# A change to a kernel

A Trainium2 kernel in raw Bass. Each change is traced through the code before it is run; then its result is given, and at the end why.

## The inputs

From the reference program:

~~~python
kernel_name = 'mk_flamingo_gated_d4_seqx_r4_d1a5c8'
~~~

The reference program's inputs, by name, type and shape:

~~~text
x: float32 [2, 1024, 256]
ctx_1024: float32 [2, 64, 256]
fside_BxS2_0: float32 [2, 64]
mask_BxSxS2_ik1: int32 [2, 1024, 64]
g_xattn: float32 [4]
g_ffn: float32 [4]
L0_xattn_Wq: float32 [256, 256]
L0_xattn_Wk: float32 [256, 256]
L0_xattn_Wv: float32 [256, 256]
L0_xattn_Wo: float32 [256, 256]
L0_ffn_Wg: float32 [8, 256]
L0_ffn_W1: float32 [8, 256, 1024]
L0_ffn_b1: float32 [8, 1024]
L0_ffn_W2: float32 [8, 1024, 256]
L0_ffn_b2: float32 [8, 256]
L1_xattn_Wq: float32 [256, 256]
L1_xattn_Wk: float32 [256, 256]
L1_xattn_Wv: float32 [256, 256]
L1_xattn_Wo: float32 [256, 256]
L1_ffn_ln1_w: float32 [256]
L1_ffn_ln2_w: float32 [256]
L1_ffn_Wq: float32 [256, 256]
L1_ffn_bq: float32 [256]
L1_ffn_Wk: float32 [256, 64]
L1_ffn_bk: float32 [64]
L1_ffn_Wv: float32 [256, 64]
L1_ffn_bv: float32 [64]
L1_ffn_qn_w: float32 [16]
L1_ffn_kn_w: float32 [16]
L1_ffn_Wg: float32 [16, 16]
L1_ffn_bg: float32 [16]
L1_ffn_Wo: float32 [256, 256]
L1_ffn_bo: float32 [256]
L1_ffn_Wr: float32 [256, 8]
L1_ffn_br: float32 [8]
L1_ffn_W1: float32 [8, 256, 1024]
L1_ffn_b1: float32 [8, 1024]
L1_ffn_W2: float32 [8, 512, 256]
L1_ffn_b2: float32 [8, 256]
L2_xattn_Wq: float32 [256, 256]
L2_xattn_bq: float32 [256]
L2_xattn_Wk: float32 [256, 256]
L2_xattn_bk: float32 [256]
L2_xattn_Wv: float32 [256, 256]
L2_xattn_bv: float32 [256]
L2_ffn_weight_q: int8 [256, 256]
L2_ffn_weight_scale: float32 [256]
L2_ffn_bias: float32 [256]
L3_xattn_ln_media_w: float32 [256]
L3_xattn_ln_media_b: float32 [256]
L3_xattn_ln_lat_w: float32 [256]
L3_xattn_ln_lat_b: float32 [256]
L3_xattn_Wq: float32 [256, 512]
L3_xattn_Wk: float32 [256, 512]
L3_xattn_Wv: float32 [256, 512]
L3_xattn_Wout: float32 [512, 256]
L3_ffn_gate_w: float32 [16, 256]
L3_ffn_w1: float32 [16, 128, 256]
L3_ffn_w2: float32 [16, 256, 128]
L3_ffn_sfc1: float32 [512, 256]
L3_ffn_sfc2: float32 [512, 256]
L3_ffn_sfc3: float32 [256, 512]
~~~

## The kernel

This version passes the check below. Parts that the changes do not touch are left out, as marked.

~~~python
from contextlib import ExitStack
import numpy as np
import concourse.bass as bass
from concourse import mybir
ALU = mybir.AluOpType
ACT = mybir.ActivationFunctionType
AX = mybir.AxisListType
F32 = mybir.dt.float32
F32R = mybir.dt.float32r
BF16 = mybir.dt.bfloat16
I32 = mybir.dt.int32
U32 = mybir.dt.uint32
I8 = mybir.dt.int8
NT = 16
# ... lines 15 to 30 left out
NSML = _layout(SML, [
# ... lines 32 to 37 left out
        self.sem, self.n = sem, 0
def settle(e, own, ins):
    own.n += 1
    ins.then_inc(own.sem, 1)
    e.wait_ge(own.sem, own.n)
def bc(ap, axis, n):
    v = ap.unsqueeze(axis)
    shape = list(v.shape)
    shape[axis] = n
    return v.broadcast_to(shape)
# ... lines 48 to 55 left out
def schedule3():
    out = []
    for u in range(138):
        now = []
        g1, g3, g2 = ([g for g in range(16) if 16 * (4 * (g // 8) + 3) + 4 * (g % 8 // 2) + 10 + g % 2 + j == u]
                      for j in (0, 2, 1))
        if 2 <= u < 130:
            now += [("turn", u - 2, 0), ("turn", u - 2, 1)]
        if 1 <= u < 129:
            now.append(("weigh", u - 1, 0))
        if u < 128:
            now.append(("score", u, 0))
        now += [("out1", g, 0) for g in g1]
        for n in range(64):
            if u in (2 * n + 5, 2 * n + 6):
                now.append(("value", n, u - 2 * n - 5))
        now += [("out3", g, 0) for g in g3]
        if 2 <= u < 130 and u % 2:
            now.append(("turn", u - 2, 2))
        now += [("out2", g, 0) for g in g2]
        if u % 4 == 3 and 2 <= (u + 5) // 4 < 32:
            now.append(("pq", (u + 5) // 4, 0))
        if u % 4 == 2 and (u + 2) // 4 < 32:
            now.append(("ctx", (u + 2) // 4, 0))
        if u < 112:
            now += [("pk", u // 16 + 1, c) for c in range(3) if u % 16 == (3, 4, 7)[c]]
            now += [("pv", u // 16 + 1, c) for c in range(3) if u % 16 == (8, 11, 12)[c]]
        out.append(now)
    return out
def banks3():
    bank, before, held = {}, {}, {}
    def take(step, b):
        bank[step], before[step] = b, held.get(b)
        held[b] = step
    for c in range(3):
        take(("pk", 0, c), c)
    for G in range(2):
        take(("pq", G, 0), 3 + G)
    for c in range(3):
        take(("pv", 0, c), c)
    n = 0
    for step in [("ctx", 0, 0)] + [s for now in schedule3() for s in now]:
        if step[0] not in ("weigh", "score", "value"):
            take(step, (4, 5, 7)[n % 3])
            n += 1
    return bank, before
def build(nc, d, out):
    with ExitStack() as ctx:
# ... lines 104 to 106 left out
        psum = ctx.enter_context(nc.psum_tensor("psum", [128, 8, 512], F32))
        def sem(name):
            return ctx.enter_context(nc.semaphore(name))
# ... lines 110 to 117 left out
        def view(off, *dims, mem=arena):
            n = int(np.prod(dims))
            v = mem[:, off:off + n]
            if len(dims) == 1:
                return v
            names = "abcdef"[:len(dims)]
            return v.rearrange(f"p ({' '.join(names)}) -> p {' '.join(names)}",
                               **{k: s for k, s in zip(names, dims)})
        def rview(off, *dims):
            return view(off, *dims, mem=rounded)
        X = view(0, NT, 256)
        XN = view(4096, NT, 256)
        oXT, oAW, oW, oR, oC = 8192, 12288, 16384, 32768, 49152
        XT = view(oXT, 2, 2048)
# ... lines 132 to 134 left out
        oCTX = oS + NSML
        ctxT = view(oCTX, 2, 128)
        oT = oCTX + 256
# ... lines 138 to 142 left out
        MS = view(oT + 176, NT)
        TG = view(oT + 192, 8)
        NBD = view(oT + 201, 1)
# ... lines 146 to 150 left out
        ident, ones = cst("ident"), cst("ones")
        xn = lambda t: XN[:, t, :]
        xs = lambda t: X[:, t, :]
# ... lines 154 to 158 left out
        s_x, s_bn, s_rs, s_xn = sem("x_tile"), sem("bn_stats"), sem("rstd"), sem("xn_tile")
        s_tp, s_xt = sem("turned"), sem("xt_cols")
        def mm(e, o, l, r, start, stop):
            return e.matmul(o, l, r, start=start, stop=stop, skip_group_check=True)
        def dve_stats(e, t, src=xs):
            settle(e, dve, e.bn_stats(ST[:, t, :], src(t)))
            e.bn_aggr(MV[:, t, :], ST[:, t, :]).then_inc(s_bn, 1)
        def pool_rstd(e, n, t, eps=1e-5, scale=1.0):
            e.wait_ge(s_bn, n)
            settle(e, pool, e.tensor_scalar(VE[:, t:t + 1], MV[:, t, 1:2], scale, eps, ALU.mult, ALU.add))
            e.tensor_tensor(RS[:, t:t + 1], VE[:, t:t + 1], cst("nhalf")[:, 0:1], ALU.pow).then_inc(s_rs, 1)
        def dve_norm(e, n, t, src=xs):
# ... lines 171 to 179 left out
        def pe_turn(e, r, i, need, src=xn):
# ... lines 181 to 245 left out
        VP = view(oR + 6144, 2, 8, 34)
# ... lines 247 to 249 left out
        SMS = [[view(oR + 7520 + 64 * b + 8 * i, 8) for i in range(3)] for b in range(2)]
        RC = view(oR + 7544, 2, 16)
        ON = view(oXT, 2, 256)
# ... lines 253 to 255 left out
        SXA = view(oR + 8192, 2, 1024)
# ... lines 257 to 263 left out
        s_kv, s_kb, s_vp, s_vz = sem("kv_prod"), sem("kb_ready"), sem("vp_ready"), sem("vp_blank")
        s_qp, s_q = sem("q_prod"), sem("q_ready")
        s_sc, s_mx, s_sb, s_ex = sem("scores"), sem("maxima"), sem("shifted"), sem("exps")
        s_vs, s_te, s_ea, s_ed = sem("v_scaled"), sem("e_turned"), sem("e_kept_a"), sem("e_kept_d")
        s_pv, s_on, s_to, s_ot, s_wo = sem("values"), sem("o_normed"), sem("o_turned"), sem("o_kept"), sem("o_prod")
# ... lines 269 to 388 left out
        def pe_weigh0(e, p):
# ... lines 390 to 394 left out
            for c in range(2):
                for i in range(2):
                    q = 2 * (p % 4) + i
                    rows = slice(32 * (q % 4), 32 * (q % 4) + 32)
# ... lines 399 to 408 left out
        def act_weigh0(e, n):
            b, q = n // 8, n % 8
            e.wait_ge(s_mx, n + 1)
            e.activation(ETS[b][:, q, :].rearrange("p (a n) -> p a n", a=2), scores0(n), ACT.Exp,
                         bias=SMS[b][0][:, q:q + 1], accum_out=SMS[b][1][:, q:q + 1]).then_inc(s_ex, 1)
# ... lines 414 to 535 left out
        def dve_xattn(e, L):
# ... lines 537 to 540 left out
            for i in range(NT + 5):
# ... lines 542 to 544 left out
                if 0 <= t < NT:
                    bk = 2 * (t % 2)
                    sv = SXA[:, t % 2, :].rearrange("p (h l) -> p h l", h=16)
# ... lines 548 to 573 left out
        def pool_xattn(e, L):
            pool_heads(e, L)
            lag = 5 if L == 1 else 3
            for i in range(1, NT + lag):
                t = i - 1
                if t < NT:
                    sv = SXA[:, t % 2, :].rearrange("p (h l) -> p h l", h=16)
# ... lines 581 to 776 left out
        def act_rows(e, x):
            for j in range(3):
                src, hi, lo = rows_parts(j)
                e.wait_ge(s_tu, 3 * x + j + 1)
                act_hi(e, hi, src, s_xpa)
        def dve_rows(e, x):
            for j in range(3):
                src, hi, lo = rows_parts(j)
                e.wait_ge(s_xpa, 3 * x + j + 1)
                dve_lo(e, lo, src, hi, s_xpd)
        def act_ffn0(e):
# ... lines 788 to 799 left out
            for x in range(8):
                for f in range(8):
# ... lines 802 to 805 left out
                    e.activation(hf.rearrange("p (c n) -> p c n", c=2), psum[:, bk:bk + 2, 0:270], ACT.Gelu,
                                 bias=sml("b1c")[:, 8 * x + f:8 * x + f + 1]).then_inc(s_gelu, 1)
# ... lines 808 to 1023 left out
        def pe_qk_turn(e, t):
            bq, bk, pq, pk = turned1(t)
# ... lines 1026 to 1034 left out
        def turned1(t):
            bq, bk = 2 + 2 * (t % 2), 6 + t % 2
            pq = psum[0:96, bq:bq + 2, :].rearrange("p a n -> p (a n)").bitcast(BF16).rearrange("p (h n) -> p h n", h=16)
            pk = psum[0:96, bk, 0:256].bitcast(BF16).rearrange("p (h n) -> p h n", h=4)
# ... lines 1039 to 1068 left out
        def pe_ffn1(e):
# ... lines 1070 to 1114 left out
            def turn(j):
# ... lines 1116 to 1173 left out
        def act_ffn1(e):
# ... lines 1175 to 1208 left out
            for u in range(len(UNITS) + 8):
                if u < len(UNITS):
                    b, j, qc, kt = UNITS[u]
                    n = 512 * (qc + 1) - max(512 * qc, 128 * kt)
                    for h in range(2):
# ... lines 1214 to 1217 left out
                        e.activation(PT[:, u % 3, 2 * h:2 * h + 2, 0:n], psum[:, bk:bk + 2, 0:n], ACT.Exp,
                                     bias=NBD[:, 0:1]).then_inc(s_ae, 1)
# ... lines 1220 to 1223 left out
            for t in range(NT):
# ... lines 1225 to 1227 left out
                e.activation(view(o + 12288 + 256 * (t % 2), 256), xn(t), ACT.Square,
                             accum_out=MS[:, t:t + 1]).then_inc(s_sm, 1)
# ... lines 1230 to 1233 left out
            def keep(j):
# ... lines 1235 to 1237 left out
                for k in range(2):
                    m = e.activation(f1_XGT[:, j % 2, k, :], psum[:, 0, 128 * k:128 * k + 128], ACT.Copy,
                                     scale=sml("ln2c")[:, k:k + 1])
# ... lines 1241 to 1448 left out
        m_CN = view(oW + 14848, 256)
# ... lines 1450 to 1470 left out
        def dve_mid(e):
# ... lines 1472 to 1487 left out
            for i in range(NT + 8):
# ... lines 1489 to 1515 left out
                if 0 <= t < NT:
                    pv = psum[:, 4, 0:272].rearrange("p (q n) -> p q n", q=8)
# ... lines 1518 to 1520 left out
                    e.tensor_tensor(m_ON[:, t % 2, :].rearrange("p (q h c) -> p q h c", q=8, h=2),
                                    pv[:, :, 0:32].rearrange("p q (h c) -> p q h c", h=2), bc(rc, 3, 16),
                                    ALU.mult).then_inc(s_on, 1)
                    e.wait_ge(s_on, PVB[2] + t + 1)
                    e.scalar_tensor_tensor(out=xs(t), in0=m_ON[:, t % 2, :], scalar=TG[:, 2:3], in1=xs(t), op0=ALU.mult,
                                           op1=ALU.add).then_inc(s_x, 1)
                    e.wait_ge(s_x, 64 + after2(t))
                    dve_stats(e, t)
                t = i
                if t < NT:
# ... lines 1531 to 1535 left out
                    e.tensor_scalar(MX[:, t % 2, :], MX[:, t % 2, :], NEG * 1e-10, None, ALU.max).then_inc(s_mx, 1)
        def pool_mid(e):
# ... lines 1538 to 1543 left out
            pool_rstd(e, 65, 15)
            pool_heads(e, 2)
            for t in range(4, NT + 4):
                if t < NT:
                    if t >= 8:
                        e.wait_ge(s_x, 48 + t - 7)
                    pool_gather(e, yb1, f1_SLI, t, m_G[:, t % 8, :], t % 8)
                pool_rstd(e, 65 + t - 3, t - 4)
            for i in range(NT + 7):
                t = i - 6
                if 0 <= t < NT:
                    pool_rstd(e, 81 + after8(t), t, 1e-10, 1.0 + 1e-5)
# ... lines 1556 to 1560 left out
                if 0 <= t < NT:
                    pool_rstd(e, 81 + after2(t), t)
                t = i
                if t < NT:
                    sv = SXA[:, t % 2, :].rearrange("p (h l) -> p h l", h=16)
                    e.wait_ge(s_mx, 32 + t + 1)
                    e.tensor_tensor(sv, sv, bc(MX[:, t % 2, :], 2, 64), ALU.subtract).then_inc(s_sb, 1)
        def pe_turn6(e, i):
            pt = psum[:, 7, :].rearrange("p (t k q) -> p t k q", t=2, k=2)
            e.wait_ge(s_xn, 81 + after8(2 * i + 1))
            if i:
                e.wait_ge(s_xt, 48 + i)
            for t in range(2):
                for k in range(2):
                    m = e.transpose(pt[:, t, k, :], xn(2 * i + t)[:, 128 * k:128 * k + 128], ident)
            m.then_inc(s_tp, 1)
        def act_turn6(e, i):
            pt = psum[:, 7, :].rearrange("p (t k q) -> p t k q", t=2, k=2)
            ov = XT[:, :, 256 * i:256 * i + 256].rearrange("p k (t q) -> p t k q", t=2)
            e.wait_ge(s_tp, 48 + i + 1)
            for k in range(2):
                m = e.activation(ov[:, :, k, :], pt[:, :, k, :], ACT.Identity, bias=sml("lbc")[:, k:k + 1],
                                 scale=sml("lwc")[:, k:k + 1])
            m.then_inc(s_xt, 1)
        def pe_mid(e):
# ... lines 1586 to 1588 left out
            e.wait_ge(s_xt, 48)
            for i in range(NT + 9):
                t = i
                if t < NT:
                    e.wait_ge(s_scp, t) if t else e.wait_ge(s_vp, 3)
                    for k in range(2):
                        mm(e, psum[:, k, :], qT[:, k, 128 * t:128 * t + 128], KB[:, k, t // 8, :], True, False)
                        m = mm(e, psum[:, k, :].rearrange("p (h l) -> p h l", h=8), idb, bc(m_AM[:, t, :], 1, 8), False, True)
                    m.then_inc(s_sc, 1)
# ... lines 1598 to 1606 left out
                if 0 <= t < NT:
                    e.wait_ge(s_ex, 32 + t + 1)
                    if t:
                        e.wait_ge(s_ea, 16 + t)
                    for q in range(8):
                        m = e.transpose(psum[:, 2 + q // 4, 128 * (q % 4):128 * (q % 4) + 128],
                                        EXA[:, t % 2, 128 * q:128 * q + 128], ident)
                    m.then_inc(s_te, 1)
                t = i - 3
                if 0 <= t < NT:
                    e.wait_ge(s_ea, 16 + t + 1)
                    if t:
                        e.wait_ge(s_on, PVB[2] + t)
                    for q in range(8):
                        m = mm(e, psum[:, 4, 34 * q:34 * q + 34], EV[:, t % 2, q, :], VP[:, t // 8, q, :], True, True)
                    m.then_inc(s_pv, 1)
# ... lines 1623 to 1633 left out
        def act_mid(e):
            act_heads(e, 2)
            e.wait_ge(s_mk, 2)
            for i in range(NT + 9):
                t = i
                if t < NT:
                    e.wait_ge(s_sc, 32 + t + 1)
                    if t >= 2:
                        e.wait_ge(s_ex, 32 + t - 1)
                    e.activation(SXA[:, t % 2, :], psum[:, 0:2, :].rearrange("p a n -> p (a n)"), ACT.Copy).then_inc(s_scp, 1)
                t = i - 1
                if 0 <= t < NT:
                    e.wait_ge(s_sb, 16 + t + 1)
                    if t >= 2:
                        e.wait_ge(s_te, 32 + t - 1)
                    e.activation(EXA[:, t % 2, :], SXA[:, t % 2, :], ACT.Exp).then_inc(s_ex, 1)
                t = i - 2
                if 0 <= t < NT:
                    e.wait_ge(s_te, 32 + t + 1)
                    if t >= 2:
                        e.wait_ge(s_pv, PVB[2] + t - 1)
                    e.activation(EV[:, t % 2].rearrange("p q n -> p (q n)"), psum[:, 2:4, :].rearrange("p a n -> p (a n)"),
                                 ACT.Copy).then_inc(s_ea, 1)
                t = i - 4
                if 0 <= t < NT:
                    e.wait_ge(s_q1, t + 1)
                    if t >= 3:
                        e.wait_ge(s_qtu, t - 2)
                    e.activation(m_QH[:, t % 3, :], m_Q1[:, t % 3, :], ACT.Identity, bias=NMAG).then_inc(s_qh, 1)
                    e.wait_ge(s_qtu, t + 1)
                    if t >= 3:
                        e.wait_ge(s_qm, t - 2)
                    e.activation(m_QTT[:, t % 3].rearrange("p k n -> p (k n)"), psum[:, 5, 0:128].bitcast(BF16),
                                 ACT.Copy).then_inc(s_qk, 1)
# ... lines 1668 to 1948 stand in the diff
            e.wait_ge(s_xn, 65)
            for k in range(2):
                m = e.transpose(psum[:, 5, 128 * k:128 * k + 128], x3_CN[:, 128 * k:128 * k + 128], ident)
            m.then_inc(s_tp, 1)
# ... lines 1953 to 1960 stand in the diff
                m = e.activation(x3_CT[:, k, :], psum[:, 5, 128 * k:128 * k + 128], ACT.Identity,
# ... lines 1962 to 1991 stand in the diff
        f3_w = o + 8192
        f3_Lg, f3_W12 = view(f3_w + 3200, NT, 16), view(f3_w + 3456, 2, NT)
        f3_GW = view(oT + 378, 16)
        f3_SLOT, f3_SLI = view(f3_w + 3488, 32), view(f3_w + 3520, 32).bitcast(U32)
        f3_S1 = view(f3_w + 3600, 2, 512)
        f3_q = f3_w + 4624
        f3_XG, f3_XGT, f3_H = view(f3_q, 4, 256), view(f3_q + 1024, 3, 2, 128), view(f3_q + 1792, 2, 128)
        f3_HTT, f3_Y, f3_SGM = view(f3_q + 2048, 2, 128), view(f3_q + 2304, 3, 256), view(f3_q + 3072, 2, 128)
        f3_G = view(oW + 4096, 8, 256)
        s_sg, s_hs = sem("shared_gate"), sem("shared_h")
        RIN3, ROUT3 = (320, 304, 0, 0), (416, 384, 208)
        def sp_ffn3(e):
            def load(j):
                if j >= 4:
                    e.wait_ge(s_bt, 23 + j - 3)
                e.dma_start(f3_XG[:, j % 4, :], xb3[128 * j:128 * j + 128, :]).then_inc(s_rin[j % 4], 16)
            e.wait_ge(s_sct[2], 16 * 32)
            for j in range(4):
                load(j)
# ... lines 2011 to 2017 left out
        def pe_shared(e, c):
            for f in range(4):
                n = 4 * c + f
                b1 = 2 * (n % 2) + 2
                e.wait_ge(s_xt, 57 + 2 * c + 2)
                if n >= 2:
                    e.wait_ge(s_hs, n - 1)
                for i, w in enumerate((f3_F1, f3_F2)):
                    for k in range(2):
                        m = mm(e, psum[:, b1 + i, :], w[:, k, 128 * f:128 * f + 128], XT[:, k, 512 * c:512 * c + 512],
# ... lines 2028 to 2042 left out
        def dve_shared(e, c):
            for f in range(4):
                n = 4 * c + f
                sv, b1 = f3_S1[:, n % 2, :], 2 * (n % 2) + 2
                e.wait_ge(s_sg, n + 1)
                settle(e, dve, e.tensor_tensor(sv, psum[:, b1, :], sv, ALU.mult))
                e.wait_ge(s_up, 64 + 2 * n + 2)
                e.tensor_tensor(f3_HS[:, f, 512 * c:512 * c + 512], psum[:, b1 + 1, :], sv, ALU.mult).then_inc(s_hs, 1)
            for t in range(4 * c, 4 * c + 4):
                e.wait_ge(s_dn, 40 + t + 1)
                e.scalar_tensor_tensor(out=xs(t), in0=psum[:, 6 + t % 2, 0:256], scalar=TG[:, 7:8], in1=xs(t), op0=ALU.mult,
                                       op1=ALU.add).then_inc(s_yd, 1)
        def pe_ffn3(e):
# ... lines 2056 to 2062 left out
            def turn(j):
# ... lines 2064 to 2066 left out
                for k in range(2):
                    m = e.transpose(psum[:, j % 2, 128 * k:128 * k + 128], f3_XG[:, j % 4, 128 * k:128 * k + 128], ident)
# ... lines 2069 to 2078 left out
            def lift(j):
# ... lines 2080 to 2082 left out
                e.transpose(psum[:, 4 + j % 2, 0:128], f3_H[:, j % 2, :], ident).then_inc(s_bl, 1)
# ... lines 2084 to 2090 left out
            turn(0)
            turn(1)
            e.wait_ge(s_wm, 192)
            for j in range(NB3 + 2):
                if j < NB3:
                    up(j)
                if j + 2 < NB3:
                    turn(j + 2)
# ... lines 2099 to 2107 left out
        def act_ffn3(e):
# ... lines 2109 to 2111 left out
            e.activation(f3_GW, f3_GW, ACT.Exp).then_inc(s_ge, 1)
            for c in range(2):
                act_shared(e, c)
            def keep(j):
# ... lines 2116 to 2118 left out
                e.activation(f3_XGT[:, j % 3, :, :].rearrange("p k n -> p (k n)"), psum[:, j % 2, 0:256],
                             ACT.Copy).then_inc(s_bx, 1)
# ... lines 2121 to 2210 left out
        def _(e):
# ... lines 2212 to 2226 left out
        def _(e):
# ... lines 2228 to 2242 left out
        def _(e):
# ... lines 2244 to 2258 left out
        def _(e):
# ... lines 2260 to 2274 left out
        def _(e):
# ... lines 2276 to 2311 left out
def lay_out(i):
    f = lambda n: np.asarray(i[n])
    tok = lambda a: np.ascontiguousarray(a.reshape(16, 128, -1).transpose(1, 0, 2))
    rows = lambda a, k: np.ascontiguousarray(a.reshape(k, 128, -1).transpose(1, 0, 2))
    a = {"cst": constants(), "x": tok(f("x"))}
    ctx = f("ctx_1024").reshape(128, 256)
# ... lines 2318 to 2393 left out
~~~

## The check

Each version is built for the chip and then run in the instruction-level simulator with its race detector on. The run must end, and the outputs must be finite and agree with the reference within bounds. A version can fail by a data race, a semaphore race, a deadlock, NaN or inf, wrong values, a read of memory that it has not written, or a refusal by the build. The simulator fills memory that was never written with NaN and refuses most reads of bytes that still belong to an earlier tile.

## Change 1, to the kernel above

~~~diff
--- before.py
+++ after.py
@@ -1668,281 +1668,224 @@
                 if i >= 9 and i % 2:
                     act_turn6(e, (i - 9) // 2)
         x3_WQ, x3_WK, x3_WV = view(oW, 2, 512), view(oW + 1024, 2, 512), view(oW + 2048, 2, 512)
-        x3_WO = view(oW + 3072, 4, 256)
-        x3_KS, x3_VS = rview(o, 2, 2, 1088), rview(o + 4352, 2, 18, 128)
-        x3_OE, x3_P, x3_CN = view(o + 8960, 4, 1024), view(o + 13056, 3, 1088), m_CN
-        x3_QS = [rview(a, 2, 2, 256) for a in (oAW, oAW + 1024)]
-        x3_PT = [rview(oW + 4096 + 4096 * i, 2, 8, 256) for i in range(3)]
-        x3_PC = [rview(4096 + 512 + 512 * i, 2, 1, 256) for i in range(3)]
-        x3_CS, x3_CT, x3_LO = view(4096, 2, 256), view(oCTX, 2, 128), view(4096 + 3328, 2, 256)
-        x3_ON, x3_OTT = view(oAW + 2048, 2, 512), view(oAW + 3072, 4, 128)
-        x3_MXC = view(oAW + 3584, 128)
-        x3_NM, x3_SM, x3_SC = (view(oAW + 3584 + 128 * i, NT, 8) for i in range(1, 4))
-        N8 = view(oT + 200, 1)
-        STEPS3 = schedule3()
-        BANK3, BEFORE3 = banks3()
-        KV3 = [("pk", 0, c) for c in range(3)] + [("pv", 0, c) for c in range(3)] \
-            + [s for now in STEPS3 for s in now if s[0] in ("pk", "pv")]
-        KV3_AT = {s: n + 1 for n, s in enumerate(KV3)}
-        KV3_KEPT = {s: sum(2 if x[0] == "pk" else 1 for x in KV3[:n + 1]) for n, s in enumerate(KV3)}
-        s_kvh, s_kvl, s_ql, s_qc = sem("kv_high"), sem("kv_low"), sem("q_low_part"), sem("q_doubled")
-        s_cx, s_cm, s_cs = sem("ctx_scores"), sem("ctx_maxima"), sem("ctx_kept")
-        s_lo, s_oe, s_to1 = sem("value_low"), sem("value_sum"), sem("oe_turned")
-        def unit3(u):
-            c, h, t = u // 4 % 4, u // 2 % 2, u % 2
-            return u // 64, u // 16 % 4, c, 2 * (u // 16 % 4) + h, 2 * c + t
-        def turn3_at(u, g):
-            return 5 * (u // 2) + (2 * (u % 2) + g if g < 2 else 4) + 1
-        def kv3_src(pr, c):
-            b = pr // 4
-            return XT[:, :, 1024 * b + 512 * c:1024 * b + 512 * c + 512] if c < 2 else x3_CT[:, :, 64 * b:64 * b + 64]
-        def k3_parts(pr, c, a):
-            n = 512 if c < 2 else 64
-            return [x3_KS[64 * i:64 * i + 64, pr % 2, a, 512 * c:512 * c + n] for i in (a, 1 - a)]
-        def v3_parts(pr, c):
-            rows, n = (128, 8) if c < 2 else (64, 2)
-            w = x3_VS[0:rows, pr % 2, 8 * c:8 * c + n, :]
-            src = psum[0:rows, BANK3["pv", pr, c], 0:64 * n].rearrange("p (x d) -> p x d", d=64)
-            return src, w[:, :, 0:64], w[:, :, 64:128]
-        def q3_first(G, part, a):
-            return x3_QS[G % 2][64 * a:64 * a + 64, part, a, :]
-        def q3_second(G, part, a):
-            return x3_QS[G % 2][64 * (1 - a):64 * (1 - a) + 64, part, a, :]
-        def turn3_dst(u, g):
-            n, t = divmod(u, 2)
-            if g < 2:
-                return (psum[:, BANK3["turn", u, g], :].rearrange("p (i n) -> p i n", n=128),
-                        x3_PT[n % 3][:, :, 4 * g:4 * g + 4, 128 * t:128 * t + 128])
-            return psum[0:64, BANK3["turn", u, g], 0:256], x3_PC[n % 3][0:64, :, 0, :]
-        def places3(u):
-            b, p, c, h, t = unit3(u)
-            bk = 2 * (u % 2)
-            sv = psum[:, bk:bk + 2, :].rearrange("p a n -> p (a n)")
-            return 8 * b + t, h, sv, x3_NM[:, 8 * b + t, h:h + 1]
-        def value3_at(n):
-            b, p, c, h, _ = unit3(2 * n)
-            return b, p, c, h, x3_OE[64 * (n % 2):64 * (n % 2) + 64, p, 256 * c:256 * c + 256], x3_LO[0:64, n % 2, :]
-        def pe_bank3(e, step):
-            s = BEFORE3[step]
-            if s is None:
+        x3_WO, x3_CN, x3_CT = view(oW + 3072, 4, 256), m_CN, view(oCTX, 2, 128)
+        x3_OE = view(4096, 4, 1024)
+        x3_QF, x3_QR = view(oAW, 3, 512), rview(oAW + 1536, 3, 512)
+        x3_MR, x3_ONE = rview(oAW + 3072, 512), rview(oAW + 3584, 128)
+        x3_KF, x3_KR, x3_VF = view(o, 2, 1088), rview(o + 2176, 2, 1088), view(o + 4352, 2, 9, 128)
+        x3_P, x3_AC = view(o + 6656, 4, 2, 512), view(o + 10752, 2, 2, 512)
+        x3_SM, x3_RC = view(o + 12800, 512), view(o + 13312, 512)
+        x3_MX, x3_M1, x3_NM = view(o + 13824, 4, 2, 3), view(o + 13848, 4, 2), view(o + 13856, 4, 65)
+        s_mi, s_mo, s_kr = sem("side_made"), sem("side_kept"), sem("side_rounded")
+        s_am, s_ar = sem("rough_scores"), sem("rough_maxima")
+        s_pa, s_oc = sem("keys_summed"), sem("values_kept")
+        FIRST3 = [("k", 0, 0), ("k", 0, 1), ("k", 0, 2), ("q", 0, 0), ("v", 0, 0), ("v", 0, 1), ("v", 0, 2), ("q", 1, 0),
+                  ("m", 0, 0)]
+        def side3(G, j):
+            n = G // 2
+            if j == 1 and G:
+                return ("s", G - 1, 0)
+            if j == 2 and G + 2 < 16:
+                return ("q", G + 2, 0)
+            if 3 <= j <= 5 and n + 1 < 8:
+                return ("v" if G % 2 else "k", n + 1, j - 3)
+            if 6 <= j <= 7 and G >= 7 and (G - 1) // 2 % 4 == 3:
+                return ("o", G - 1, j - 6)
+            if j == 8 and G + 1 < 16:
+                return ("m", G + 1, 0)
+            return None
+        SIDE3 = FIRST3 + [side3(G, j) for G in range(16) for j in range(9) if side3(G, j)] + [("s", 15, 0), ("o", 15, 0),
+                                                                                               ("o", 15, 1)]
+        SIDE3_AT = {s: i for i, s in enumerate(SIDE3)}
+        SIDE3_KEPT = {s: sum(x[0] != "o" for x in SIDE3[:i + 1]) for i, s in enumerate(SIDE3)}
+        SIDE3_ROUNDED = {s: sum(x[0] in "kq" for x in SIDE3[:i + 1]) for i, s in enumerate(SIDE3)}
+        def block3(G):
+            return G // 8, G // 2 % 4, G % 2
+        def tiles3(G, i):
+            t = 8 * (G // 8) + 4 * (G % 2) + 2 * i
+            return t, t + 1
+        def side_bank3(s):
+            i = SIDE3_AT[s]
+            return i if i < 8 else 7
+        def pe_side3(e, s):
+            kind, a, c = s
+            i, bk = SIDE3_AT[s], side_bank3(s)
+            if i >= 8:
+                was = SIDE3[i - 1]
+                e.wait_ge(s_x, 96 + SIDE_OUT3[was]) if was[0] == "o" else e.wait_ge(s_mo, SIDE3_KEPT[was])
+            if kind == "k":
+                b, p, n = a // 4, a % 4, 512 if c < 2 else 64
+                src = XT[:, :, 1024 * b + 512 * c:1024 * b + 512 * c + 512] if c < 2 else x3_CT[:, :, 64 * b:64 * b + 64]
+                for k in range(2):
+                    m = mm(e, psum[:, bk, 0:n], x3_WK[:, k, 128 * p:128 * p + 128], src[:, k, :], k == 0, k == 1)
+            elif kind == "v":
+                b, p, rows = a // 4, a % 4, 128 if c < 2 else 64
+                src = XT[:, :, 1024 * b + 512 * c:1024 * b + 512 * c + 512] if c < 2 else x3_CT[:, :, 64 * b:64 * b + 64]
+                for x in range(4 if c < 2 else 1):
+                    for k in range(2):
+                        m = mm(e, psum[0:rows, bk, 128 * x:128 * x + 128], src[:, k, rows * x:rows * x + rows],
+                               x3_WV[:, k, 128 * p:128 * p + 128], k == 0, k == 1)
+            elif kind == "q":
+                b, p, h = block3(a)
+                for k in range(2):
+                    m = mm(e, psum[:, bk, :], x3_WQ[:, k, 128 * p:128 * p + 128],
+                           XT[:, k, 1024 * b + 512 * h:1024 * b + 512 * h + 512], k == 0, k == 1)
+            elif kind == "m":
+                e.wait_ge(s_mx, 48 + a + 1)
+                for t in range(4):
+                    m = mm(e, psum[0:65, bk, 128 * t:128 * t + 128], x3_NM[:, t, :], ident, True, True)
+            elif kind == "s":
+                e.wait_ge(s_pa, 8 * a + 8)
+                for x in range(2):
+                    m = mm(e, psum[64 * x:64 * x + 64, bk, :], ones[:, 0:64], x3_AC[:, a % 2, x, :], True, True)
+            else:
+                e.wait_ge(s_on, 40 + a + 1)
+                for y, t in enumerate(tiles3(a, c)):
+                    for p in range(4):
+                        m = mm(e, psum[:, bk, 256 * y:256 * y + 256], x3_OE[:, p, 128 * (t % 8):128 * (t % 8) + 128],
+                               x3_WO[:, p, :], p == 0, p == 3)
+            m.then_inc(s_mi, 1)
+        SIDE_OUT3 = {("o", G, i): tiles3(G, i)[1] + 1 for G in (6, 7, 14, 15) for i in range(2)}
+        def act_side3(e, s):
+            kind, a, c = s
+            if kind == "o":
                 return
-            k, i, j = s
-            if k in ("pk", "pv"):
-                e.wait_ge(s_kvl, KV3_KEPT[s])
-            elif k == "pq":
-                e.wait_ge(s_ql, 2 * i + 2)
-            elif k == "ctx":
-                e.wait_ge(s_cs, i + 1)
-            elif k == "turn":
-                e.wait_ge(s_ed, 16 + turn3_at(i, j))
-            elif k == "out1":
-                e.wait_ge(s_on, 40 + i + 1)
-            elif k == "out2":
-                e.wait_ge(s_ot, 16 + i + 1)
+            bk = side_bank3(s)
+            e.wait_ge(s_mi, SIDE3_AT[s] + 1)
+            if kind == "k":
+                n = 512 if c < 2 else 64
+                e.activation(x3_KF[:, a % 2, 512 * c:512 * c + n], psum[:, bk, 0:n], ACT.Copy).then_inc(s_mo, 1)
+            elif kind == "v":
+                if c < 2:
+                    m = e.activation(x3_VF[:, a % 2, 4 * c:4 * c + 4, :].rearrange("p x n -> p (x n)"), psum[:, bk, :],
+                                     ACT.Copy)
+                else:
+                    m = e.activation(x3_VF[0:64, a % 2, 8, :], psum[0:64, bk, 0:128], ACT.Copy)
+                m.then_inc(s_mo, 1)
+            elif kind == "q":
+                e.activation(x3_QF[:, a % 3, :], psum[:, bk, :], ACT.Copy).then_inc(s_mo, 1)
+            elif kind == "m":
+                e.activation(x3_MR[0:65, :], psum[0:65, bk, :], ACT.Copy).then_inc(s_mo, 1)
             else:
-                e.wait_ge(s_x, 96 + i + 1)
-        def pe_step3(e, step):
-            kind, i, j = step
-            bk = BANK3.get(step)
-            if bk is not None:
-                pe_bank3(e, step)
-            if kind == "pk":
-                src, n = kv3_src(i, j), 512 if j < 2 else 64
-                for k in range(2):
-                    m = mm(e, psum[:, bk, 0:n], x3_WK[:, k, 128 * (i % 4):128 * (i % 4) + 128], src[:, k, :], k == 0, k == 1)
-                m.then_inc(s_kv, 1)
-            elif kind == "pv":
-                src, rows = kv3_src(i, j), 128 if j < 2 else 64
-                for a in range(4 if j < 2 else 1):
-                    for k in range(2):
-                        m = mm(e, psum[0:rows, bk, 128 * a:128 * a + 128], src[:, k, rows * a:rows * a + rows],
-                               x3_WV[:, k, 128 * (i % 4):128 * (i % 4) + 128], k == 0, k == 1)
-                m.then_inc(s_kv, 1)
-            elif kind == "pq":
-                b, p, c, _, _ = unit3(4 * i)
-                for k in range(2):
-                    m = mm(e, psum[:, bk, 0:256], x3_WQ[:, k, 128 * p:128 * p + 128],
-                           XT[:, k, 1024 * b + 256 * c:1024 * b + 256 * c + 256], k == 0, k == 1)
-                m.then_inc(s_qp, 1)
-            elif kind == "ctx":
-                e.wait_ge(s_qc, 4 * i + 4)
-                e.wait_ge(s_kvl, KV3_KEPT["pk", i // 4, 2])
-                for a in range(4):
-                    for part in range(2):
-                        m = mm(e, psum[:, bk, 64 * a:64 * a + 64],
-                               x3_QS[i % 2][:, part, a // 2, 128 * (a % 2):128 * (a % 2) + 128],
-                               x3_KS[:, i // 4 % 2, a // 2, 1024:1088], part == 0, part == 1)
-                m.then_inc(s_cx, 1)
-            elif kind == "score":
-                t, a, b0 = i % 2, i // 2 % 2, 2 * (i % 2)
-                e.wait_ge(s_qc, 4 * (i // 4) + 4)
-                e.wait_ge(s_kvl, KV3_KEPT["pk", i // 16, 1])
-                if i >= 2:
-                    e.wait_ge(s_ex, 48 + 2 * i - 3)
-                elif i == 0:
-                    e.wait_ge(s_kvl, KV3_KEPT["pv", 0, 1])
+                if a:
+                    e.wait_ge(s_on, 40 + a)
+                e.activation(x3_SM, psum[:, bk, :], ACT.Copy).then_inc(s_mo, 1)
+        def dve_side3(e, s):
+            kind, a, c = s
+            if kind in "vms":
+                return
+            if kind == "k":
+                n = slice(512 * c, 512 * c + 512 if c < 2 else 1088)
+                e.wait_ge(s_mo, SIDE3_KEPT[s])
+                e.tensor_copy(x3_KR[:, a % 2, n], x3_KF[:, a % 2, n]).then_inc(s_kr, 1)
+            elif kind == "q":
+                e.wait_ge(s_mo, SIDE3_KEPT[s])
+                e.tensor_copy(x3_QR[:, a % 3, :], x3_QF[:, a % 3, :]).then_inc(s_kr, 1)
+            else:
+                bk = side_bank3(s)
+                e.wait_ge(s_mi, SIDE3_AT[s] + 1)
+                for y, t in enumerate(tiles3(a, c)):
+                    e.scalar_tensor_tensor(out=xs(t), in0=psum[:, bk, 256 * y:256 * y + 256], scalar=TG[:, 3:4], in1=xs(t),
+                                           op0=ALU.mult, op1=ALU.add).then_inc(s_x, 1)
+                for t in tiles3(a, c):
+                    e.wait_ge(s_x, 96 + t + 1)
+                    dve_stats(e, t)
+        def rough3(G, i):
+            return (2, 3) if G == 0 and i % 2 else (5, 6)
+        def pe_rough3(e, G, i):
+            n, bk = G // 2, rough3(G, i)
+            if i == 0:
+                e.wait_ge(s_kr, max(SIDE3_ROUNDED["q", G, 0], SIDE3_ROUNDED["k", n, 2]))
+            if G:
+                e.wait_ge(s_ar, 2 * (9 * G + i) if i or G > 1 else 18)
+            elif i >= 2:
+                e.wait_ge(s_ar, 2 * i - 2)
+            for a in range(2):
+                r = slice(64 * a, 64 * a + 64)
+                if i == 0:
+                    for t in range(4):
+                        m = mm(e, psum[:, bk[a], 64 * t:64 * t + 64], x3_QR[r, G % 3, 128 * t:128 * t + 128],
+                               x3_KR[r, n % 2, 1024:1088], True, True)
                 else:
-                    e.wait_ge(s_kvl, KV3_KEPT["pv", 0, 2])
-                for part in range(2):
-                    for c in range(2):
-                        m = mm(e, psum[:, b0 + c, :], x3_QS[i // 4 % 2][:, part, a, 128 * t:128 * t + 128],
-                               x3_KS[:, i // 16 % 2, a, 512 * c:512 * c + 512], part == 0, part == 1)
-                m.then_inc(s_sc, 1)
-            elif kind == "turn":
-                e.wait_ge(s_ex, 48 + 2 * i + 2)
-                if j < 2:
-                    for a in range(4):
-                        m = e.transpose(psum[:, bk, 128 * a:128 * a + 128],
-                                        x3_P[:, i % 3, 512 * j + 128 * a:512 * j + 128 * a + 128], ident)
+                    t, c = (i - 1) // 2, (i - 1) % 2
+                    m = mm(e, psum[:, bk[a], :], x3_QR[r, G % 3, 128 * t:128 * t + 128],
+                           x3_KR[r, n % 2, 512 * c:512 * c + 512], True, True)
+                m.then_inc(s_am, 1)
+        def dve_rough3(e, G, i):
+            bk = rough3(G, i)
+            for a in range(2):
+                e.wait_ge(s_am, 2 * (9 * G + i) + a + 1)
+                if i == 0:
+                    m = e.tensor_reduce(x3_MX[:, :, a, 2], psum[:, bk[a], 0:256].rearrange("p (t l) -> p t l", t=4), AX.X,
+                                        ALU.max)
                 else:
-                    for a in range(2):
-                        m = e.transpose(psum[0:64, bk, 128 * a:128 * a + 128], x3_P[:, (i - 1 + a) % 3, 1024:1088], ident)
-                m.then_inc(s_te, 1)
-            elif kind == "value":
-                e.wait_ge(s_ed, 16 + turn3_at(2 * i + 1, 2))
-                e.wait_ge(s_kvl, KV3_KEPT["pv", i // 8, 2])
-                if i and j == 0:
-                    e.wait_ge(s_oe, i)
-                for a in (range(5) if j == 0 else range(5, 9)):
-                    w = x3_PT[i % 3][:, :, a, :] if a < 8 else x3_PC[i % 3][0:64, :, 0, :]
-                    for part in range(2):
-                        m = mm(e, psum[:, 6, 0:256], x3_VS[0:128 if a < 8 else 64, i // 8 % 2, 2 * a + i % 2, :], w[:, part, :],
-                               (a, part) == (0, 0), (a, part) == (8, 1))
-                if j:
-                    m.then_inc(s_pv, 1)
-            elif kind == "out1":
-                e.wait_ge(s_oe, 32 * (i // 8) + 24 + 2 * (i % 8 // 2) + 2)
-                for k in range(4):
-                    m = e.transpose(psum[:, bk, 128 * k:128 * k + 128],
-                                    x3_OE[:, k, 128 * (i % 8):128 * (i % 8) + 128], ident)
-                m.then_inc(s_to1, 1)
-            elif kind == "out2":
-                e.wait_ge(s_on, 40 + i + 1)
-                for k in range(4):
-                    m = e.transpose(psum[:, bk, 128 * k:128 * k + 128], x3_ON[:, i % 2, 128 * k:128 * k + 128], ident)
-                m.then_inc(s_to, 1)
-            elif kind == "out3":
-                e.wait_ge(s_ot, 16 + i + 1)
-                for k in range(4):
-                    m = mm(e, psum[:, bk, 0:256], x3_OTT[:, k, :], x3_WO[:, k, :], k == 0, k == 3)
-                m.then_inc(s_wo, 1)
-        def act_step3(e, step):
-            kind, i, j = step
-            bk = BANK3.get(step)
-            if kind == "pk":
-                n = 512 if j < 2 else 64
-                e.wait_ge(s_kv, 6 + KV3_AT[step])
-                for a in range(2):
-                    e.activation(k3_parts(i, j, a)[0], psum[64 * a:64 * a + 64, bk, 0:n], ACT.Copy).then_inc(s_kvh, 1)
-            elif kind == "pv":
-                src, hi, lo = v3_parts(i, j)
-                e.wait_ge(s_kv, 6 + KV3_AT[step])
-                e.activation(hi, src, ACT.Copy).then_inc(s_kvh, 1)
-            elif kind == "pq":
-                e.wait_ge(s_qp, 24 + i + 1)
-                for a in range(2):
-                    e.activation(q3_first(i, 0, a), psum[64 * a:64 * a + 64, bk, 0:256], ACT.Copy).then_inc(s_q, 1)
-            elif kind == "ctx":
-                e.wait_ge(s_cx, i + 1)
-                e.wait_ge(s_cm, i + 1)
-                if i >= 2:
-                    e.wait_ge(s_ex, 48 + 8 * (i - 1))
-                e.activation(x3_CS[:, i % 2, :], psum[:, bk, 0:256], ACT.Copy).then_inc(s_cs, 1)
-            elif kind == "weigh":
-                g, h, sv, nm = places3(i)
-                e.wait_ge(s_mx, 48 + i + 1)
-                if i >= 3:
-                    e.wait_ge(s_te, 48 + 5 * ((i - 3) // 2 + 1))
-                e.activation(x3_P[:, i % 3, 0:1024], sv, ACT.Exp, bias=nm, scale=0.125,
-                             accum_out=x3_SM[:, g, h:h + 1]).then_inc(s_ex, 1)
-                e.wait_ge(s_cs, i // 4 + 1)
-                e.activation(x3_P[:, i % 3, 1024:1088], x3_CS[:, i // 4 % 2, 64 * (i % 4):64 * (i % 4) + 64], ACT.Exp,
-                             bias=nm, scale=0.125, accum_out=x3_SC[:, g, h:h + 1]).then_inc(s_ex, 1)
-            elif kind == "turn":
-                src, dst = turn3_dst(i, j)
-                e.wait_ge(s_te, 48 + turn3_at(i, j))
-                e.activation(dst[:, 0], src, ACT.Copy).then_inc(s_ea, 1)
-            elif kind == "value" and j:
-                b, p, c, h, hi, lo = value3_at(i)
-                e.wait_ge(s_pv, 40 + i + 1)
-                if i >= 2:
-                    e.wait_ge(s_oe, i - 1)
-                e.activation(lo, psum[64:128, 6, 0:256], ACT.Copy).then_inc(s_lo, 1)
-            elif kind == "out2":
-                e.wait_ge(s_to, 16 + i + 1)
-                if i:
-                    e.wait_ge(s_wo, 32 + i)
-                e.activation(x3_OTT.rearrange("p k n -> p (k n)"), psum[:, bk, :], ACT.Copy).then_inc(s_ot, 1)
-        def dve_low3(e, dst, src, hi, sig):
-            e.scalar_tensor_tensor(out=dst, in0=src, scalar=1.0, in1=hi, op0=ALU.mult, op1=ALU.subtract).then_inc(sig, 1)
-        def dve_step3(e, step):
-            kind, i, j = step
-            bk = BANK3.get(step)
-            if kind == "pk":
-                n = 512 if j < 2 else 64
-                for a in range(2):
-                    hi, lo = k3_parts(i, j, a)
-                    e.wait_ge(s_kvh, KV3_KEPT[step] - 1 + a)
-                    dve_low3(e, lo, psum[64 * a:64 * a + 64, bk, 0:n], hi, s_kvl)
-            elif kind == "pv":
-                src, hi, lo = v3_parts(i, j)
-                e.wait_ge(s_kvh, KV3_KEPT[step])
-                dve_low3(e, lo, src, hi, s_kvl)
-            elif kind == "pq":
-                for a in range(2):
-                    e.wait_ge(s_q, 24 + 2 * i + a + 1)
-                    dve_low3(e, q3_first(i, 1, a), psum[64 * a:64 * a + 64, bk, 0:256], q3_first(i, 0, a), s_ql)
-            elif kind == "ctx":
-                e.wait_ge(s_cx, i + 1)
-                e.tensor_reduce(x3_MXC[:, 4 * i:4 * i + 4], psum[:, bk, 0:256].rearrange("p (h l) -> p h l", h=4), AX.X,
-                                ALU.max).then_inc(s_cm, 1)
-            elif kind == "score":
-                g, h, sv, nm = places3(i)
-                e.wait_ge(s_sc, 48 + i + 1)
-                settle(e, dve, e.tensor_reduce(nm, sv, AX.X, ALU.max))
-                e.wait_ge(s_cm, i // 4 + 1)
-                e.scalar_tensor_tensor(out=nm, in0=nm, scalar=x3_MXC[:, i:i + 1], in1=N8, op0=ALU.max,
-                                       op1=ALU.mult).then_inc(s_mx, 1)
-            elif kind == "turn":
-                src, dst = turn3_dst(i, j)
-                e.wait_ge(s_ea, 32 + turn3_at(i, j))
-                dve_low3(e, dst[:, 1], src, dst[:, 0], s_ed)
-            elif kind == "value" and j:
-                b, p, c, h, hi, lo = value3_at(i)
-                e.wait_ge(s_lo, i + 1)
-                if b:
-                    e.wait_ge(s_to1, 2 * c + 2)
-                e.tensor_tensor(hi, psum[0:64, 6, 0:256], lo, ALU.add).then_inc(s_oe, 1)
-                if h == 7:
-                    g = slice(8 * b + 2 * c, 8 * b + 2 * c + 2)
-                    e.wait_ge(s_ex, 48 + 4 * i + 4)
-                    settle(e, dve, e.tensor_tensor(x3_SM[:, g, :], x3_SM[:, g, :], x3_SC[:, g, :], ALU.add))
-                    settle(e, dve, e.reciprocal(x3_SM[:, g, :], x3_SM[:, g, :]))
-            elif kind == "out1":
-                e.wait_ge(s_to1, i + 1)
-                if i >= 2:
-                    e.wait_ge(s_to, 16 + i - 1)
-                e.tensor_tensor(x3_ON[:, i % 2, :].rearrange("p (h c) -> p h c", h=8),
-                                psum[:, bk, :].rearrange("p (h c) -> p h c", h=8), bc(x3_SM[:, i, :], 2, 64),
-                                ALU.mult).then_inc(s_on, 1)
-            elif kind == "out3":
-                e.wait_ge(s_wo, 32 + i + 1)
-                e.scalar_tensor_tensor(out=xs(i), in0=psum[:, bk, 0:256], scalar=TG[:, 3:4], in1=xs(i), op0=ALU.mult,
-                                       op1=ALU.add).then_inc(s_x, 1)
-                e.wait_ge(s_x, 96 + i + 1)
-                dve_stats(e, i)
-        def steps3():
-            for c in range(3):
-                yield ("pk", 0, c)
-            for G in range(2):
-                yield ("pq", G, 0)
-            for c in range(3):
-                yield ("pv", 0, c)
-            yield ("ctx", 0, 0)
-            for now in STEPS3:
-                yield from now
+                    m = e.tensor_reduce(x3_MX[:, (i - 1) // 2, a, (i - 1) % 2:(i - 1) % 2 + 1], psum[:, bk[a], :], AX.X,
+                                        ALU.max)
+                m.then_inc(s_ar, 1)
+        def dve_maxima3(e, G):
+            e.wait_ge(s_ar, 18 * G + 18)
+            settle(e, dve, e.tensor_reduce(x3_M1, x3_MX, AX.X, ALU.max))
+            e.tensor_scalar(x3_NM[:, :, 0:65:64], x3_M1, -1.0, None, ALU.mult).then_inc(s_mx, 1)
+        def pe_scores3(e, G, j):
+            n, g, rows = G // 2, 9 * G + j, 128 if j < 8 else 64
+            if g >= 2:
+                e.wait_ge(s_ex, 48 + g - 1)
+            for a in range(2):
+                r = slice(64 * a, 64 * a + 64)
+                mm(e, psum[0:rows, 2 * (g % 2) + a, :], x3_KF[r, n % 2, 128 * j:128 * j + rows], x3_QF[r, G % 3, :], True, False)
+            if j == 0:
+                e.wait_ge(s_mo, SIDE3_KEPT["m", G, 0])
+            for a in range(2):
+                m = mm(e, psum[0:rows, 2 * (g % 2) + a, :], x3_ONE[64 * a:64 * a + 1, 0:rows], x3_MR[64 * a:64 * a + 1, :],
+                       False, True)
+            m.then_inc(s_sc, 1)
+        def pe_values3(e, G, j):
+            n, g, rows = G // 2, 9 * G + j, 128 if j < 8 else 64
+            e.wait_ge(s_ex, 48 + g + 1)
+            if j == 0 and G:
+                e.wait_ge(s_oc, G)
+            for a in range(2):
+                m = mm(e, psum[64 * a:64 * a + 64, 4, :], x3_VF[0:rows, n % 2, j, 64 * a:64 * a + 64], x3_P[0:rows, g % 4, a, :],
+                       j == 0, j == 8)
+            m.then_inc(s_pv, 1)
+        def act_weigh3(e, G, j):
+            g, rows = 9 * G + j, 128 if j < 8 else 64
+            e.wait_ge(s_sc, 48 + g + 1)
+            if g >= 4:
+                e.wait_ge(s_pv, 40 + g - 3)
+                e.wait_ge(s_pa, 8 * ((g - 4) // 9) + max((g - 4) % 9, 1))
+            bk = 2 * (g % 2)
+            e.activation(x3_P[0:rows, g % 4].rearrange("p a n -> p (a n)"),
+                         psum[0:rows, bk:bk + 2, :].rearrange("p a n -> p (a n)"), ACT.Exp, scale=0.125).then_inc(s_ex, 1)
+        def act_values3(e, G):
+            b, p, h = block3(G)
+            e.wait_ge(s_pv, 40 + 9 * G + 9)
+            e.activation(x3_OE[:, p, 512 * h:512 * h + 512], psum[:, 4, :], ACT.Copy).then_inc(s_oc, 1)
+        def dve_divide3(e, G, i):
+            b, p, h = block3(G)
+            if i == 0:
+                e.wait_ge(s_mo, SIDE3_KEPT["s", G, 0])
+            m = e.reciprocal(x3_RC[:, 128 * i:128 * i + 128], x3_SM[:, 128 * i:128 * i + 128])
+            if i == 3:
+                settle(e, dve, m)
+                e.wait_ge(s_oc, G + 1)
+                ov = x3_OE[:, p, 512 * h:512 * h + 512]
+                e.tensor_tensor(ov, ov, x3_RC, ALU.mult).then_inc(s_on, 1)
+        def pool_sum3(e, G, j):
+            g, rows = 9 * G + j, 128 if j < 8 else 64
+            ac = x3_AC[0:rows, G % 2]
+            e.wait_ge(s_ex, 48 + g + 1)
+            if j == 1:
+                if G >= 2:
+                    e.wait_ge(s_mi, SIDE3_AT["s", G - 2, 0] + 1)
+                m = e.tensor_tensor(ac, x3_P[:, (g - 1) % 4], x3_P[:, g % 4], ALU.add)
+            else:
+                e.wait_ge(s_pa, 8 * G + j - 1)
+                m = e.tensor_tensor(ac, ac, x3_P[0:rows, g % 4], ALU.add)
+            m.then_inc(s_pa, 1)
         def sp_xattn3(e):
-            e.wait_ge(s_pv, 40 + 64)
+            e.wait_ge(s_xt, 57)
+            e.wait_ge(s_x, 96)
             e.dma_start(view(oW + 12288, 3072), d["w3b"][:, 8192:8192 + 3072]).then_inc(s_w3, 16)
             e.dma_start(view(oW + 4096, 8192), d["w3b"][:, 0:8192]).then_inc(s_wm, 16)
         def pe_xattn3(e):
@@ -1953,8 +1896,27 @@
             e.wait_ge(s_w3, 16)
             e.wait_ge(s_x, 96)
             e.wait_ge(s_xt, 57)
-            for step in steps3():
-                pe_step3(e, step)
+            for s in FIRST3[:8]:
+                pe_side3(e, s)
+            e.wait_ge(s_mo, SIDE3_KEPT[FIRST3[7]])
+            for i in range(9):
+                pe_rough3(e, 0, i)
+            pe_side3(e, FIRST3[8])
+            for G in range(16):
+                for j in range(9):
+                    pe_scores3(e, G, j)
+                    if G + 1 < 16:
+                        pe_rough3(e, G + 1, j)
+                    if j >= 2:
+                        pe_values3(e, G, j - 2)
+                    elif G:
+                        pe_values3(e, G - 1, j + 7)
+                    if side3(G, j):
+                        pe_side3(e, side3(G, j))
+            pe_values3(e, 15, 7)
+            pe_values3(e, 15, 8)
+            for s in SIDE3[-3:]:
+                pe_side3(e, s)
         def act_xattn3(e):
             e.wait_ge(s_tp, 57)
             for k in range(2):
@@ -1962,30 +1924,53 @@
                                  bias=sml("mbc")[:, k:k + 1], scale=sml("mwc")[:, k:k + 1])
             m.then_inc(s_xt, 1)
             e.wait_ge(s_x, 96)
-            for step in steps3():
-                act_step3(e, step)
+            for s in FIRST3:
+                act_side3(e, s)
+            for G in range(16):
+                for j in range(9):
+                    act_weigh3(e, G, j)
+                    if j == 1 and G:
+                        act_values3(e, G - 1)
+                    if side3(G, j):
+                        act_side3(e, side3(G, j))
+            act_values3(e, 15)
+            act_side3(e, SIDE3[-3])
         def dve_xattn3(e):
             e.wait_ge(s_xt, 57)
-            for step in steps3():
-                dve_step3(e, step)
+            e.wait_ge(s_x, 96)
+            e.memset(x3_NM, 0.0)
+            e.tensor_copy(x3_ONE, ones)
+            for s in FIRST3[:8]:
+                dve_side3(e, s)
+            for i in range(9):
+                dve_rough3(e, 0, i)
+            dve_maxima3(e, 0)
+            for G in range(16):
+                for j in range(9):
+                    if G + 1 < 16:
+                        dve_rough3(e, G + 1, j)
+                    if 2 <= j <= 5 and G:
+                        dve_divide3(e, G - 1, j - 2)
+                    if side3(G, j):
+                        dve_side3(e, side3(G, j))
+                if G + 1 < 16:
+                    dve_maxima3(e, G + 1)
+            for i in range(4):
+                dve_divide3(e, 15, i)
+            for s in SIDE3[-2:]:
+                dve_side3(e, s)
         def pool_xattn3(e):
-            settle(e, pool, e.memset(N8, -0.125))
             e.wait_ge(s_x, 96)
-            copies = 0
-            for kind, i, j in steps3():
-                if kind == "pq":
-                    copies = 4 * i + 4
-                    for a in range(2):
-                        e.wait_ge(s_q, 24 + 2 * i + a + 1)
-                        e.tensor_copy(q3_second(i, 0, a), q3_first(i, 0, a)).then_inc(s_qc, 1)
-                        e.wait_ge(s_ql, 2 * i + a + 1)
-                        e.tensor_copy(q3_second(i, 1, a), q3_first(i, 1, a)).then_inc(s_qc, 1)
-                elif kind == "out1" and i >= 2:
-                    e.wait_ge(s_qc, copies)
-                    pool_rstd(e, 113 + i - 1, i - 2)
-                    e.wait_ge(s_rs, 113 + i - 1)
-            for t in (14, 15):
-                pool_rstd(e, 113 + t + 1, t)
+            for G in range(16):
+                for j in range(1, 9):
+                    pool_sum3(e, G, j)
+                if G in (7, 8, 15):
+                    for i in range(2):
+                        for t in tiles3(G - 1, i):
+                            pool_rstd(e, 113 + t + 1, t)
+            for i in range(2):
+                for t in tiles3(15, i):
+                    pool_rstd(e, 113 + t + 1, t)
         f3_W1, f3_W2 = view(oW + 4096, 16, 2, 128), view(oW + 8192, 16, 256)
         f3_F1, f3_F2, f3_F3 = view(oW + 12288, 2, 512), view(oW + 13312, 2, 512), view(oW + 14336, 4, 256)
         f3_HS = view(o, 4, 2048)
~~~

### Trace

1. The diff, hunk by hunk.
- Hunk 1: the split-precision attention is replaced. New views (`x3_QF/QR`, `x3_KF/KR`, `x3_VF`, `x3_P`, `x3_AC`, `x3_MR`, `x3_ONE`, `x3_MX`, `x3_NM`); `x3_OE` moves to 4096. New semaphores `s_mi, s_mo, s_kr, s_am, s_ar, s_pa, s_oc`. PSUM: side steps in banks 0 to 7 then 7, rough scores in 5/6 (2/3), scores in 0 to 3, values in 4. `sp_xattn3` waits on `s_xt` 57 and `s_x` 96.
- Hunk 2: PE order.
- Hunk 3: ACT, DVE and Pool orders; two unsignalled DVE writes, `memset(x3_NM)` and `tensor_copy(x3_ONE)`; the `N8` memset goes.

2. Space. Views from `o` end at 13856 + 260 = 14116; the old ones ended at 13056 + 3264 = 16320. The `oAW` views end at 3584 + 128 = 3712, under 4096. No growth.

3. Counts at exit. `s_ex` 48 + 144 = 192, `s_sc` 48 + 144, `s_pv` 40 + 144, `s_mx` 48 + 16, `s_on` 40 + 16, `s_x` 96 + 16. The old totals differ for the first four (`s_ex` reached 48 + 256). The printed FFN3 waits use `s_xt`, `s_hs`, `s_bt`, `s_up`, `s_dn`, `s_sg`, `s_wm`, `s_sct`; others are left out and not judged.

4. Side schedule. `"o"` needs G ≥ 7 and (G−1)//2 % 4 == 3: G = 7, 8, 15, giving blocks 6, 7, 14, with 15 appended. `tiles3`: 6 → 0..3, 7 → 4..7, 14 → 8..11, 15 → 12..15, so `s_x` rises in tile order and `96 + t + 1` fits. Bank 7 reuse waits on `s_mo` of the previous step, or `s_x` after an `"o"`. `("q",1,0)` is index 7 in bank 7, and `("m",0,0)` waits for its copy. Closed.

5. Rough banks. G = 0, i = 0 writes 5/6 after `s_mo >= SIDE3_KEPT[FIRST3[7]]` = 8, so all first copies are done. i = 2 waits `s_ar >= 2`, the reduces of i = 0; i = 3 waits 4. G = 1, i = 0 waits 18; G = 1, i = 1 waits 20; G = 15, i = 8 waits 286, the reduces of i = 7. Scores g = 1 write banks 2/3 after `pe_rough3(1, 0)` waited 18. The banks are free each time.

6. Row tiles in one bank. The Trainium skill, "TensorE: Matmul & The Clock Gate", ties the row position to the operands' start partition, and "PSUM — Partial Sum Buffer" forbids two row tiles writing one bank together. In `pe_scores3` and `pe_rough3`, a = 0 (rows 0..63) and a = 1 (rows 64..127) use different banks: `2 * (g % 2) + a`, `bk[a]`. The rank-one matmul uses partition 64a and the same bank as its group. In `pe_values3` and `"s"` the halves are column tiles on separate quadrants, so each `start` clears only its own bits. The four 64-column rough matmuls each start and stop alone.

7. `x3_P` slot g % 4. Exp g waits `s_pv >= 40 + g − 3` (values of g−4) and `s_pa`. g = 4: `max(0,1)` = 1, the j = 1 sum that reads slots 0 and 1. g = 13: g−4 = 9, wait 8 + 1 = 9, block 1's first sum. g = 143: g−4 = 139, 8·15 + 4 = 124, the sum at j = 4. Matches.

8. Bank 4 and `x3_OE`. Values j = 0 wait `s_oc >= G`. `act_values3(8)` overwrites `x3_OE[:, 0, 0:512]`, read by `("o",6,·)` at G = 7; it waits `s_pv` of block 8, incremented by later matmuls, which complete in program order. Block 9 overwrites columns 512.. after `("o",7,·)` at G = 8, likewise. `x3_OE` aliases `XN`, whose readers finished by `s_xt` 57, which PE waits for at entry.

9. `x3_SM`, `x3_RC`. The copy for block a waits `s_on >= 40 + a`. The four reciprocals write disjoint columns and only the last is settled; VectorE is a strict FIFO, so the settle on the last follows the first three. Reciprocals of the next block follow `s_mo` of that copy, which waited `s_on`. Ordered.

10. `x3_MX`, `x3_NM`, `x3_MR`. `dve_rough3(G+1, 0)` rewrites `x3_MX` after the settled reduce of `dve_maxima3(G)`. `x3_NM` of G+1 is written after DVE waited `s_am` for rough (G+1, 8). `("m",G,0)` was issued at iteration G−1, j = 8, earlier on PE, so its read is done. Does `("m",G+1,0)` deadlock? At j = 8 PE issues rough (G+1, 8) first, DVE then runs the maxima, and `s_mx` reaches 48 + G + 2. No cycle. The ACT copy into `x3_MR` follows `s_mi` of a matmul issued after scores (G, 8), the last reader.

11. The two unsignalled DVE writes. `memset(x3_NM)` has no increment, but DVE waits `s_ar >= 18`, its own later increments, before the `tensor_scalar` rewrite. `x3_ONE` is read by PE after `s_mx`, also later on DVE. The old contents at `o + 13856` and `oAW + 3584` are covered by `s_xt` 57 and `s_x` 96 as far as printed; the remaining views of the mid phase are left out.

12. K, Q, V slots. `("k",n+1,c)` at even G writes slot (n+1) % 2, last read by scores of G−1 and rough G−1, earlier on PE. `("q",G+2)` writes slot (G+2) % 3, last read in block G−1. `("v",n+1)` at odd G, j ≥ 3, overwrites pair n−1's slot, last used at iteration G−1, j = 1. Scores read `x3_KF`, `x3_QF` after rough G waited `s_kr`, which follows `s_mo`. Values of G = 2 need `("v",1,2)`: the later side step `("m",2,0)` waited for its copy. Closed.

13. Pool. `pool_sum3` waits `s_pa` on its own previous add; j = 1 waits `("s",G−2)`. j = 8 adds only partitions 0..63, and both inputs start at partition 0. `pool_rstd` for block 6 waits `s_bn >= 114..117` after the sums of G = 7; those stats need `("o",6,·)` at G = 7, j = 6, 7, which need no Pool work of G = 8. Same for G = 8 and 15. `settle` inside it keeps `VE` ordered.

14. Weight DMAs. They now write `oW + 4096..15360` right after `s_xt` 57 and `s_x` 96. `m_CN` at `oW + 14848` lies inside; its transposes give `s_tp` 57, whose ACT reads give `s_xt` 57. The new attention uses only `oW..oW + 4096`. `pe_xattn3` waits `s_w3 >= 16`, and SP now increments `s_w3` earlier, but only after `s_xt` 57, which follows PE's transposes; the first `s_w3` DMA and any SP wait on it are left out, so this is not resolved from the printed lines.

15. Values. The subtracted maximum is rounded to float32r, but the same shift enters numerator and denominator, so it cancels. The shift −max is added before `scale=0.125`. Column 0 of `x3_NM` lands on partition 0, column 64 on partition 64, matching heads a = 0, 1. The sums on partitions 64x.. match the value rows of head x. Rough scores only approximate the maximum, so the exponent stays near zero at most.

16. Weighing. No printed wait is short and no cycle is found. Open points are the `s_w3` ordering, mid-phase users of the early DMA range, and float32r one-partition matmuls mixed into an fp32 group, where the Trainium skill does not say. The riskiest new access is the early DMA over `m_CN`, closed by `e.wait_ge(s_xt, 57)`. The forecast is a pass.

Verdict before the run: it passes the check (chance of passing: 57 in 100).

### Result

The version passed the check.

## Why change 1 passed

A near version failed with a semaphore race:

~~~text
SemaphoreRace: DVE (I-19030) waits for semaphore $244 side_kept >= 3, which can be met by DVE (I-19028) (incremented it to 2), Activation (I-14579) (incremented it to 3) and also by Activation (I-14579) (incremented it to 3), Activation (I-14581) (incremented it to 4): on hardware the wait may pass after either.
~~~

From that version to this one:

~~~diff
--- before.py
+++ after.py
@@ -1677,5 +1677,5 @@
         x3_SM, x3_RC = view(o + 12800, 512), view(o + 13312, 512)
         x3_MX, x3_M1, x3_NM = view(o + 13824, 4, 2, 3), view(o + 13848, 4, 2), view(o + 13856, 4, 65)
-        s_mi, s_mo = sem("side_made"), sem("side_kept")
+        s_mi, s_mo, s_kr = sem("side_made"), sem("side_kept"), sem("side_rounded")
         s_am, s_ar = sem("rough_scores"), sem("rough_maxima")
         s_pa, s_oc = sem("keys_summed"), sem("values_kept")
@@ -1698,5 +1698,6 @@
                                                                                                ("o", 15, 1)]
         SIDE3_AT = {s: i for i, s in enumerate(SIDE3)}
-        SIDE3_KEPT = {s: sum({"k": 2, "q": 2, "o": 0}.get(x[0], 1) for x in SIDE3[:i + 1]) for i, s in enumerate(SIDE3)}
+        SIDE3_KEPT = {s: sum(x[0] != "o" for x in SIDE3[:i + 1]) for i, s in enumerate(SIDE3)}
+        SIDE3_ROUNDED = {s: sum(x[0] in "kq" for x in SIDE3[:i + 1]) for i, s in enumerate(SIDE3)}
         def block3(G):
             return G // 8, G // 2 % 4, G % 2
@@ -1776,9 +1777,9 @@
             if kind == "k":
                 n = slice(512 * c, 512 * c + 512 if c < 2 else 1088)
-                e.wait_ge(s_mo, SIDE3_KEPT[s] - 1)
-                e.tensor_copy(x3_KR[:, a % 2, n], x3_KF[:, a % 2, n]).then_inc(s_mo, 1)
+                e.wait_ge(s_mo, SIDE3_KEPT[s])
+                e.tensor_copy(x3_KR[:, a % 2, n], x3_KF[:, a % 2, n]).then_inc(s_kr, 1)
             elif kind == "q":
-                e.wait_ge(s_mo, SIDE3_KEPT[s] - 1)
-                e.tensor_copy(x3_QR[:, a % 3, :], x3_QF[:, a % 3, :]).then_inc(s_mo, 1)
+                e.wait_ge(s_mo, SIDE3_KEPT[s])
+                e.tensor_copy(x3_QR[:, a % 3, :], x3_QF[:, a % 3, :]).then_inc(s_kr, 1)
             else:
                 bk = side_bank3(s)
@@ -1794,4 +1795,6 @@
         def pe_rough3(e, G, i):
             n, bk = G // 2, rough3(G, i)
+            if i == 0:
+                e.wait_ge(s_kr, max(SIDE3_ROUNDED["q", G, 0], SIDE3_ROUNDED["k", n, 2]))
             if G:
                 e.wait_ge(s_ar, 2 * (9 * G + i) if i or G > 1 else 18)
~~~

The easiest place to break is `s_mo` (`side_kept`) during `FIRST3`, where PE fills banks 0 to 7 without waiting for copies and ScalarE copies them back to back. The deciding rule comes from the message: an increment that a wait does not count, but that can help meet it in place of a counted one, must be ordered after the wait or after the increments that it counts.

In the near version both ScalarE and VectorE incremented `s_mo`, with k and q steps counted twice. For `("k", 0, 1)` the count was 4, so `e.wait_ge(s_mo, SIDE3_KEPT[s] - 1)` waited for 3, which is the DVE wait `side_kept >= 3`: no other printed DVE wait on `s_mo` asks for 3. The message gives two ways to meet it: the DVE increment with an Activation increment (I-14579), or that same Activation increment with the next one (I-14581) and without the DVE increment.

In the passing version `act_side3` is the only incrementer of `s_mo`, and `SIDE3_KEPT` counts each non-`"o"` step once. The rounding copies signal `.then_inc(s_kr, 1)`, and only VectorE increments `s_kr`. Each count now names one instruction. The added line `e.wait_ge(s_kr, max(SIDE3_ROUNDED["q", G, 0], SIDE3_ROUNDED["k", n, 2]))` orders the rough matmuls after `x3_QR` and `x3_KR` are written; for G = 0 it waits for 4. The chip was not run.

The trace in hindsight. Steps 5 and 12 decided it, using the `s_mo` counts and the `s_kr` wait, but the trace never checked who increments each new semaphore, which is where the near version failed; it named the early DMA over `m_CN` as riskiest instead. Steps 3, 11 and 14 rested on left-out lines, and step 8 gave `s_xt` 57 as the end of the `XN` readers without showing it. The pass settles, for the simulator only, the `s_w3` ordering, the mid-phase users of the early DMA range and the float32r matmuls in an fp32 group. The trace named no fault.

To carry over. When a change adds counting semaphores for a chain of steps across engines, list the incrementers of each one. Where two engines increment the same semaphore, check whether one can run ahead and meet a waited count without the other.
